# Two-layer pre-activation group-norm and 1x1-convolution stack, image-resident in SBUF, with hand-placed semaphores on five engines

A Trainium2 kernel in raw Bass, reviewed for correctness before it was run.

## The reference

~~~python
import numpy as np
import jax
import jax.numpy as jnp
def _softmax(x, axis=-1):
    return jax.nn.softmax(x, axis=axis)
def _gelu(x):
    return jax.nn.gelu(x, approximate=True)
def _silu(x):
    return jax.nn.silu(x)
def _sigmoid(x):
    return jax.nn.sigmoid(x)
def _layernorm(x, axis=-1, eps=1e-5):
    m = jnp.mean(x, axis=axis, keepdims=True)
    v = jnp.var(x, axis=axis, keepdims=True)
    return (x - m) / jnp.sqrt(v + eps)
def _scatter_add(tgt, idx, src, axis=0):
    return tgt.at[idx].add(src)
def _segment_sum(src, seg, n):
    return jax.ops.segment_sum(src, seg, n)
kernel_name = 'mk_conv_preact_d2_conv_nhwc512_5986df'
def setup_inputs(seed: int = 0):
    np.random.seed(seed)
    _w = jnp.asarray
    def _rec_inputs():
        import jax
        import jax.numpy as jnp
        _gk = jax.random.key(seed)
        x = -0.000125 + 0.9999 * jax.random.normal(jax.random.fold_in(_gk, 1), (8, 64, 128, 512), jnp.float32)
        return x
    x = _rec_inputs()
    def _L0_conv_setup():
        import jax, jax.numpy as jnp
        import numpy as np
        B, T1, T2, D, O = (8, 64, 128, 512, 512)
        key = jax.random.key(seed)
        k1, k2, k3 = jax.random.split(key, 3)
        X = jax.random.normal(k1, (B, T1, T2, D), dtype=jnp.float32)
        W = jax.random.normal(k2, (D, O), dtype=jnp.float32) * (1.0 / np.sqrt(D))
        b = jax.random.normal(k3, (O,), dtype=jnp.float32) * 0.01
        return {'X': X, 'W': W, 'b': b}
    _L0_conv_all = _L0_conv_setup()
    _L0_conv_in = {k: v for k, v in _L0_conv_all.items() if k in ('W', 'b', )}
    del _L0_conv_all
    def _L1_conv_setup():
        import jax, jax.numpy as jnp
        import numpy as np
        B, T1, T2, D, O = (8, 64, 128, 512, 512)
        key = jax.random.key(seed)
        k1, k2, k3 = jax.random.split(key, 3)
        X = jax.random.normal(k1, (B, T1, T2, D), dtype=jnp.float32)
        W = jax.random.normal(k2, (D, O), dtype=jnp.float32) * (1.0 / np.sqrt(D))
        b = jax.random.normal(k3, (O,), dtype=jnp.float32) * 0.01
        return {'X': X, 'W': W, 'b': b}
    _L1_conv_all = _L1_conv_setup()
    _L1_conv_in = {k: v for k, v in _L1_conv_all.items() if k in ('W', 'b', )}
    del _L1_conv_all
    return {
        "x": x,
        "L0_conv_W": _L0_conv_in["W"],
        "L0_conv_b": _L0_conv_in["b"],
        "L1_conv_W": _L1_conv_in["W"],
        "L1_conv_b": _L1_conv_in["b"],
    }
def reference(x, L0_conv_W, L0_conv_b, L1_conv_W, L1_conv_b):
    import jax
    import jax.numpy as jnp
    def _L0_conv_ref(X, W, b):
        import jax, jax.numpy as jnp
        import numpy as np
        B, T1, T2, D, O = (8, 64, 128, 512, 512)
        return jnp.tanh(jnp.einsum('btsd,do->btso', X, W) + b)
    def _L1_conv_ref(X, W, b):
        import jax, jax.numpy as jnp
        import numpy as np
        B, T1, T2, D, O = (8, 64, 128, 512, 512)
        return jnp.tanh(jnp.einsum('btsd,do->btso', X, W) + b)
    def _gn(v, G=32, eps=1e-5):
        B_, H_, W_, C_ = v.shape
        g = v.reshape(B_, H_, W_, G, C_ // G)
        m = jnp.mean(g, axis=(1, 2, 4), keepdims=True)
        s = jnp.var(g, axis=(1, 2, 4), keepdims=True)
        return ((g - m) / jnp.sqrt(s + eps)).reshape(v.shape)
    def _ln_c(v, eps=1e-6):
        m = jnp.mean(v, axis=-1, keepdims=True)
        s = jnp.var(v, axis=-1, keepdims=True)
        return (v - m) / jnp.sqrt(s + eps)
    def _ln_t(v, eps=1e-5):
        m = jnp.mean(v, axis=-1, keepdims=True)
        s = jnp.var(v, axis=-1, keepdims=True)
        return (v - m) / jnp.sqrt(s + eps)
    def _to_tokens(v):
        B_, H_, W_, C_ = v.shape
        return v.reshape(B_, H_ * W_, C_)
    def _from_tokens(t, like):
        return t.reshape(like.shape)
    x = x + _L0_conv_ref(_gn(x), L0_conv_W, L0_conv_b)
    x = x + _L1_conv_ref(_gn(x), L1_conv_W, L1_conv_b)
    return x
_drawn_inputs = setup_inputs
def setup_inputs(seed=0):
    import zlib
    import numpy as np
    out = dict(_drawn_inputs(seed))
    spreads = {}
    factors = {'L0_conv_b': 8.0, 'L1_conv_b': 8.0}
    for name, (base, spread) in spreads.items():
        noise = np.random.default_rng([zlib.crc32(name.encode()), seed]).standard_normal(out[name].shape)
        drawn = base * np.exp(spread * noise) if base else spread * noise
        out[name] = jnp.asarray(drawn.astype(out[name].dtype))
    for name, factor in factors.items():
        out[name] = (out[name] * factor).astype(out[name].dtype)
    return out
~~~

## The kernel

A first version; none has passed the check yet.

The kernel keeps one image resident, transposed to channels-by-tokens, in a 128 KiB ring, and runs both residual layers on it with split float32r matmuls (high and low parts). Group statistics come from `bn_stats`/`bn_aggr`, a block-averaging matmul across the 16 channels of each group, and a power of -0.5 on GpSimd. While layer 1 finishes with a chunk, its result is transposed and stored, and the same chunk of the next image is loaded into the freed ring slot. The last unit of each layer runs output-by-output, so that the next layer's or next image's statistics can be computed between its matmul steps.

~~~python
from contextlib import ExitStack
import concourse.bass as bass
from concourse import mybir
F32 = mybir.dt.float32
F32R = mybir.dt.float32r
ALU = mybir.AluOpType
ACT = mybir.ActivationFunctionType
P = 128
IMAGES, HEIGHT, WIDTH, CHANNELS = 8, 64, 128, 512
GROUPS = 32
PER_GROUP = CHANNELS // GROUPS
EPS = 1e-5
LAYERS = 2
TOKENS = HEIGHT * WIDTH
KT = CHANNELS // P
CHUNK = 512
CHUNKS = TOKENS // CHUNK
TB = CHUNK // P
UNITS = LAYERS * CHUNKS
LAST = CHUNKS - 1
STEPS = KT * KT
BN = 6
def preact_conv_stack(nc, x, w0, b0, w1, b1, out):
    x_rows = x.rearrange("n h w c -> n (h w) c").rearrange("n (p j t) c -> n j p t c", p=P, t=TB)
    out_rows = out.rearrange("n h w c -> n (h w) c").rearrange("n (p j t) c -> n j p t c", p=P, t=TB)
    with ExitStack() as ctx:
        def sb(name, shape, dt=F32):
            return ctx.enter_context(nc.sbuf_tensor(name, shape, dt))
        def psum(name, shape):
            return ctx.enter_context(nc.psum_tensor(name, shape, F32))
        def sem(name):
            return ctx.enter_context(nc.semaphore(name))
        ring = sb("ring", [P, CHUNKS, KT, CHUNK])
        w_hi = sb("w_hi", [P, LAYERS, KT, CHANNELS], F32R)
        w_lo = sb("w_lo", [P, LAYERS, KT, CHANNELS], F32R)
        x_hi = sb("x_hi", [P, KT, CHUNK], F32R)
        x_lo = sb("x_lo", [P, KT, CHUNK], F32R)
        xn = sb("xn", [P, 2, CHUNK])
        th = sb("th", [P, 2, CHUNK])
        y = sb("y", [P, KT, CHUNK])
        rows_in = sb("rows_in", [P, 2, TB, CHANNELS])
        rows_out = sb("rows_out", [P, 2, TB // 2, CHANNELS])
        bias = sb("bias", [P, LAYERS, KT])
        ident = sb("ident", [P, P])
        group_mean = sb("group_mean", [P, P])
        stats = sb("stats", [P, LAYERS, KT, CHUNKS * BN])
        agg = sb("agg", [P, KT, 2])
        mean = sb("mean", [P, KT])
        diff = sb("diff", [P, KT])
        spread = sb("spread", [P, KT])
        var_eps = sb("var_eps", [P, KT])
        power = sb("power", [P, 1])
        rstd = sb("rstd", [P, KT])
        w_raw = [y, rows_out[:, :, :, :].rearrange("p a t c -> p (a t) c")]
        acc = [psum(f"acc{o}", [P, CHUNK]) for o in range(KT)]
        turn_in = [psum(f"turn_in{i}", [P, CHUNK]) for i in range(2)]
        turn_out = psum("turn_out", [P, CHANNELS])
        small = psum("small", [P, CHUNK])
        zeroed = sem("zeroed")
        consts = sem("consts")
        w_come = [sem(f"w_come{l}") for l in range(LAYERS)]
        bias_come = sem("bias_come")
        w_high = sem("w_high")
        w_split = sem("w_split")
        rows_come = [sem(f"rows_come{i}") for i in range(2)]
        stored = [sem(f"stored{i}") for i in range(2)]
        turned_in = sem("turned_in")
        ring_filled = sem("ring_filled")
        turned_out = sem("turned_out")
        out_copied = sem("out_copied")
        xn_ready = sem("xn_ready")
        hi_ready = sem("hi_ready")
        lo_ready = sem("lo_ready")
        steps_done = sem("steps_done")
        tanh_done = sem("tanh_done")
        added = sem("added")
        stats_done = sem("stats_done")
        agg_ready = sem("agg_ready")
        mean_done = sem("mean_done")
        mean_kept = sem("mean_kept")
        diff_ready = sem("diff_ready")
        spread_ready = sem("spread_ready")
        spread_done = sem("spread_done")
        var_ready = sem("var_ready")
        rstd_ready = sem("rstd_ready")
        def used(u, k, by_output):
            return STEPS * u + ((KT - 1) * KT + k + 1 if by_output else KT * (k + 1))
        def summed(u, o, by_output):
            return STEPS * u + (KT * (o + 1) if by_output else (KT - 1) * KT + o + 1)
        block = ctx.enter_context(nc.Block())
        @block.sync
        def _(sp):
            def load(n, c, half, wait=True):
                if wait:
                    sp.wait_ge(turned_in, KT * (CHUNKS * n + c - 1))
                sp.dma_start(rows_in[:, half], x_rows[n, c]).then_inc(rows_come[half], 16)
            def store(n, c):
                for h in range(2):
                    sp.wait_ge(out_copied, TB * (CHUNKS * n + c) + 2 * h + 2)
                    sp.dma_start(out_rows[n, c, :, 2 * h:2 * h + 2], rows_out[:, h])\
                        .then_inc(stored[h], 16)
            for c in range(2):
                load(0, c, c, wait=False)
            for l, (w, b) in enumerate(((w0, b0), (w1, b1))):
                sp.dma_start(w_raw[l][:, :, :], w.rearrange("(k p) o -> p k o", p=P)).then_inc(w_come[l], 16)
                with nc.allow_non_contiguous_dma(reason="one bias value per partition"):
                    sp.dma_start(bias[:, l, :], b.rearrange("(o p) -> p o", p=P)).then_inc(bias_come, 16)
            with sp.Fori(1, CHUNKS // 2) as pair:
                for h in range(2):
                    load(0, 2 * pair + h, h)
            with sp.Fori(0, IMAGES - 1) as n:
                for c in range(2):
                    load(n + 1, c, c)
                with sp.Fori(0, CHUNKS // 2 - 1) as pair:
                    for h in range(2):
                        store(n, 2 * pair + h)
                        load(n + 1, 2 * pair + h + 2, h)
                for c in range(CHUNKS - 2, CHUNKS):
                    store(n, c)
            with sp.Fori(0, CHUNKS) as c:
                store(IMAGES - 1, c)
            for h in range(2):
                sp.wait_ge(stored[h], 16 * IMAGES * CHUNKS)
        @block.gpsimd
        def _(pool):
            pool.memset(ident[:, :], 0.0).then_inc(zeroed, 1)
            pool.memset(group_mean[:, :], 1.0 / PER_GROUP).then_inc(zeroed, 1)
            pool.memset(power[:, :], -0.5).then_inc(consts, 1)
            pool.wait_ge(zeroed, 2)
            pool.affine_select(out=ident[:, :], in_=ident[:, :], compare_op=ALU.not_equal, fill=1.0,
                               base=0, pattern=[[-1, P]], channel_multiplier=1).then_inc(consts, 1)
            blocks = group_mean[:, :].rearrange("p (g i) -> p g i", i=PER_GROUP)
            pool.affine_select(out=blocks, in_=blocks, compare_op=ALU.is_ge, fill=0.0, base=0,
                               pattern=[[-PER_GROUP, P // PER_GROUP], [0, PER_GROUP]],
                               channel_multiplier=1).then_inc(zeroed, 1)
            pool.wait_ge(zeroed, 3)
            pool.affine_select(out=blocks, in_=blocks, compare_op=ALU.is_ge, fill=0.0, base=PER_GROUP - 1,
                               pattern=[[PER_GROUP, P // PER_GROUP], [0, PER_GROUP]],
                               channel_multiplier=-1).then_inc(consts, 1)
            pool.wait_ge(consts, 1)
            with pool.Fori(0, IMAGES * LAYERS) as s:
                for k in range(KT):
                    pool.wait_ge(var_ready, KT * s + k + 1)
                    pool.tensor_tensor(rstd[:, k:k + 1], var_eps[:, k:k + 1], power[:, :], ALU.pow)\
                        .then_inc(rstd_ready, 1)
        @block.tensor
        def _(pe):
            def step(u, layer, by_output, s, first=False):
                o, k = divmod(s, KT) if by_output else (s % KT, s // KT)
                if (by_output and o == 0) or (not by_output and o == 0):
                    pe.wait_ge(lo_ready, KT * u + k + 1)
                if k == 0 and not first:
                    pe.wait_ge(tanh_done, KT * (u - 1) + o + 1)
                cols = slice(o * P, (o + 1) * P)
                pe.matmul(acc[o][:, :], w_lo[:, layer, k, cols], x_hi[:, k], start=(k == 0), stop=False)
                pe.matmul(acc[o][:, :], w_hi[:, layer, k, cols], x_lo[:, k], start=False, stop=False)
                pe.matmul(acc[o][:, :], w_hi[:, layer, k, cols], x_hi[:, k], start=False,
                          stop=(k == KT - 1)).then_inc(steps_done, 1)
            def bring_in(n, c, half, k, first=False):
                if k == 0:
                    pe.wait_ge(rows_come[half], 8 * (CHUNKS * n + c - half) + 16)
                if not first:
                    pe.wait_ge(ring_filled, KT * (CHUNKS * n + c) + k - 1)
                for t in range(TB):
                    mm = pe.transpose(turn_in[k % 2][:, t * P:(t + 1) * P],
                                      rows_in[:, half, t, k * P:(k + 1) * P], ident[:, :])
                mm.then_inc(turned_in, 1)
            def take_out(n, c, t):
                if t == 0:
                    pe.wait_ge(added, KT * (UNITS * n + CHUNKS + c + 1))
                pe.wait_ge(out_copied, TB * (CHUNKS * n + c) + t)
                for k in range(KT):
                    mm = pe.transpose(turn_out[:, k * P:(k + 1) * P], y[:, k, t * P:(t + 1) * P], ident[:, :])
                mm.then_inc(turned_out, 1)
            def mean_over_group(stage, k):
                pe.wait_ge(agg_ready, KT * stage + k + 1)
                pe.matmul(small[:, k:k + 1], group_mean[:, :], agg[:, k, 0:1], start=True, stop=True)\
                    .then_inc(mean_done, 1)
            def spread_over_group(stage, k):
                pe.wait_ge(spread_ready, KT * stage + k + 1)
                pe.matmul(small[:, KT + k:KT + k + 1], group_mean[:, :], spread[:, k:k + 1],
                          start=True, stop=True).then_inc(spread_done, 1)
            def unit(u, layer, by_output, between, first=False):
                for s in range(STEPS):
                    step(u, layer, by_output, s, first)
                    for what, *args in between.get(s, ()):
                        what(*args)
            def middle(n, layer, incoming):
                with pe.Fori(0, CHUNKS // 2 - 1) as pair:
                    for h in range(2):
                        j = 2 * pair + h + 1
                        c = j - 1
                        between = {}
                        if layer == 1:
                            between = {2 + 2 * t: [(take_out, n, c, t)] for t in range(TB)}
                            if incoming:
                                for k in range(KT):
                                    between[3 + 2 * k] = [(bring_in, n + 1, c, h, k)]
                        unit(UNITS * n + CHUNKS * layer + j, layer, False, between)
            def layer0_first(n, first=False):
                between = {}
                if not first:
                    stage = LAYERS * n
                    between = {2 + 2 * t: [(take_out, n - 1, LAST, t)] for t in range(TB)}
                    between[0] = [(spread_over_group, stage, 2)]
                    between[4].append((mean_over_group, stage, 3))
                    between[5] = [(spread_over_group, stage, 3)]
                unit(UNITS * n, 0, False, between, first)
            def layer0_rest(n):
                middle(n, 0, False)
                stage = LAYERS * n + 1
                unit(UNITS * n + LAST, 0, True,
                     {7: [(mean_over_group, stage, 0)], 8: [(spread_over_group, stage, 0)],
                      11: [(mean_over_group, stage, 1)], 12: [(spread_over_group, stage, 1)],
                      15: [(mean_over_group, stage, 2)]})
            def layer1(n, incoming):
                stage = LAYERS * n + 1
                unit(UNITS * n + CHUNKS, 1, False,
                     {0: [(spread_over_group, stage, 2)], 3: [(mean_over_group, stage, 3)],
                      4: [(spread_over_group, stage, 3)]})
                middle(n, 1, incoming)
                between = {2 + t: [(take_out, n, LAST - 1, t)] for t in range(TB)}
                if incoming:
                    stage = LAYERS * (n + 1)
                    between[5].append((bring_in, n + 1, LAST - 1, 0, 0))
                    between[6] = [(bring_in, n + 1, LAST - 1, 0, 1)]
                    between[7] = [(bring_in, n + 1, LAST - 1, 0, 2)]
                    between[8] = [(bring_in, n + 1, LAST - 1, 0, 3)]
                    between[9] = [(bring_in, n + 1, LAST, 1, 0)]
                    between[10] = [(bring_in, n + 1, LAST, 1, 1), (mean_over_group, stage, 0)]
                    between[11] = [(mean_over_group, stage, 1), (spread_over_group, stage, 0)]
                    between[12] = [(bring_in, n + 1, LAST, 1, 2), (spread_over_group, stage, 1)]
                    between[14] = [(bring_in, n + 1, LAST, 1, 3)]
                    between[15] = [(mean_over_group, stage, 2)]
                unit(UNITS * n + CHUNKS + LAST, 1, True, between)
            pe.wait_ge(consts, 3)
            for c in range(2):
                for k in range(KT):
                    bring_in(0, c, c, k, first=(c == 0 and k < 2))
            with pe.Fori(1, CHUNKS // 2) as pair:
                for h in range(2):
                    for k in range(KT):
                        bring_in(0, 2 * pair + h, h, k)
            for k in range(KT):
                mean_over_group(0, k)
                spread_over_group(0, k)
            pe.wait_ge(w_split, LAYERS)
            layer0_first(0, first=True)
            with pe.Fori(0, IMAGES - 1) as n:
                layer0_rest(n)
                layer1(n, True)
                layer0_first(n + 1)
            layer0_rest(IMAGES - 1)
            layer1(IMAGES - 1, False)
            for t in range(TB):
                take_out(IMAGES - 1, LAST, t)
        @block.scalar
        def _(act):
            def high(u, k, by_output, first=False):
                act.wait_ge(xn_ready, KT * u + k + 1)
                if not first:
                    act.wait_ge(steps_done, used(u - 1, k, by_output))
                act.activation(x_hi[:, k], xn[:, k % 2], ACT.Copy).then_inc(hi_ready, 1)
            def squash(u, layer, o, by_output):
                act.wait_ge(steps_done, summed(u, o, by_output))
                if by_output or o >= 2:
                    act.wait_ge(added, KT * u + o - 1)
                act.activation(th[:, o % 2], acc[o][:, :], ACT.Tanh, bias=bias[:, layer, o:o + 1])\
                    .then_inc(tanh_done, 1)
            def fill_ring(n, c, k, first=False):
                act.wait_ge(turned_in, KT * (CHUNKS * n + c) + k + 1)
                if not first:
                    act.wait_ge(added, KT * (UNITS * (n - 1) + CHUNKS + c) + k + 1)
                act.activation(ring[:, c, k], turn_in[k % 2][:, :], ACT.Copy).then_inc(ring_filled, 1)
            def copy_out(n, c, t):
                act.wait_ge(turned_out, TB * (CHUNKS * n + c) + t + 1)
                if t % 2 == 0:
                    act.wait_ge(stored[t // 2], 16 * (CHUNKS * n + c))
                act.activation(rows_out[:, t // 2, t % 2], turn_out[:, :], ACT.Copy).then_inc(out_copied, 1)
            def finish_last(u, layer):
                for o in range(KT - 1):
                    squash(u - 1, layer, o, False)
                high(u, KT - 1, False)
                squash(u - 1, layer, KT - 1, False)
            def middle(n, layer, incoming):
                def one(u, c):
                    finish_last(u, layer)
                    for k in range(KT - 1):
                        if layer == 1:
                            for t in ((0, 1), (2, 3), ())[k]:
                                copy_out(n, c, t)
                                if incoming:
                                    fill_ring(n + 1, c, t)
                        high(u + 1, k, False)
                with act.Fori(0, CHUNKS // 2 - 1) as pair:
                    for h in range(2):
                        one(UNITS * n + CHUNKS * layer + 2 * pair + h + 1, 2 * pair + h)
            def layer0_first(n, first=False):
                u = UNITS * n
                if not first:
                    for t in range(TB - 1):
                        copy_out(n - 1, LAST, t)
                high(u, KT - 1, True, first)
                if not first:
                    copy_out(n - 1, LAST, TB - 1)
                for k in range(KT - 1):
                    high(u + 1, k, False)
            def layer0_rest(n):
                middle(n, 0, False)
                u = UNITS * n + LAST
                finish_last(u, 0)
                squash(u, 0, 0, True)
                squash(u, 0, 1, True)
                squash(u, 0, 2, True)
                high(u + 1, 0, True)
                high(u + 1, 1, True)
                squash(u, 0, 3, True)
                high(u + 1, 2, True)
            def layer1(n, incoming):
                u = UNITS * n + CHUNKS
                high(u, KT - 1, True)
                for k in range(KT - 1):
                    high(u + 1, k, False)
                middle(n, 1, incoming)
                u = u + LAST
                finish_last(u, 1)
                copy_out(n, LAST - 1, 0)
                copy_out(n, LAST - 1, 1)
                squash(u, 1, 0, True)
                copy_out(n, LAST - 1, 2)
                copy_out(n, LAST - 1, 3)
                if incoming:
                    for k in range(3):
                        fill_ring(n + 1, LAST - 1, k)
                squash(u, 1, 1, True)
                if incoming:
                    fill_ring(n + 1, LAST - 1, 3)
                    fill_ring(n + 1, LAST, 0)
                    fill_ring(n + 1, LAST, 1)
                squash(u, 1, 2, True)
                if incoming:
                    high(u + 1, 0, True)
                    fill_ring(n + 1, LAST, 2)
                    high(u + 1, 1, True)
                squash(u, 1, 3, True)
                if incoming:
                    fill_ring(n + 1, LAST, 3)
                    high(u + 1, 2, True)
            act.wait_ge(bias_come, 16 * LAYERS)
            with act.Fori(0, CHUNKS) as c:
                for k in range(KT):
                    fill_ring(0, c, k, first=True)
            for k in range(KT - 1):
                high(0, k, True, first=True)
            layer0_first(0, first=True)
            with act.Fori(0, IMAGES - 1) as n:
                layer0_rest(n)
                layer1(n, True)
                layer0_first(n + 1)
            layer0_rest(IMAGES - 1)
            layer1(IMAGES - 1, False)
            for t in range(TB):
                copy_out(IMAGES - 1, LAST, t)
        @block.vector
        def _(dve):
            def normalize(u, chunk, k, first=False):
                if not first:
                    dve.wait_ge(hi_ready, KT * u + k - 1)
                dve.tensor_scalar(xn[:, k % 2], ring[:, chunk, k], mean[:, k:k + 1], rstd[:, k:k + 1],
                                  ALU.subtract, ALU.mult).then_inc(xn_ready, 1)
            def low(u, k):
                dve.wait_ge(hi_ready, KT * u + k + 1)
                dve.tensor_tensor(x_lo[:, k], xn[:, k % 2], x_hi[:, k].bitcast(F32), ALU.subtract)\
                    .then_inc(lo_ready, 1)
            def add(u, n, layer, chunk, o):
                dve.wait_ge(tanh_done, KT * u + o + 1)
                if layer == 0:
                    dve.tensor_tensor(ring[:, chunk, o], ring[:, chunk, o], th[:, o % 2], ALU.add)\
                        .then_inc(added, 1)
                else:
                    dve.wait_ge(turned_out, TB * (CHUNKS * n + chunk))
                    dve.tensor_tensor(y[:, o], ring[:, chunk, o], th[:, o % 2], ALU.add).then_inc(added, 1)
            def stats_of_sum(u, n, chunk, o):
                dve.wait_ge(added, KT * u + o + 1)
                dve.bn_stats(stats[:, 1, o, bass.ds(chunk * BN, BN)], ring[:, chunk, o]).then_inc(stats_done, 1)
            def stats_of_input(n, chunk, k):
                dve.wait_ge(ring_filled, KT * (CHUNKS * n + chunk) + k + 1)
                dve.bn_stats(stats[:, 0, k, bass.ds(chunk * BN, BN)], ring[:, chunk, k]).then_inc(stats_done, 1)
            def aggregate(stage, layer, k):
                dve.wait_ge(stats_done, KT * CHUNKS * stage + KT * LAST + k + 1)
                dve.bn_aggr(agg[:, k], stats[:, layer, k]).then_inc(agg_ready, 1)
            def group_mean_and_spread(stage, k):
                dve.wait_ge(mean_done, KT * stage + k + 1)
                dve.tensor_copy(mean[:, k:k + 1], small[:, k:k + 1]).then_inc(mean_kept, 1)
                dve.wait_ge(mean_kept, KT * stage + k + 1)
                dve.tensor_tensor(diff[:, k:k + 1], agg[:, k, 0:1], mean[:, k:k + 1], ALU.subtract)\
                    .then_inc(diff_ready, 1)
                dve.wait_ge(diff_ready, KT * stage + k + 1)
                dve.scalar_tensor_tensor(spread[:, k:k + 1], diff[:, k:k + 1], diff[:, k:k + 1],
                                         agg[:, k, 1:2], ALU.mult, ALU.add).then_inc(spread_ready, 1)
            def group_variance(stage, k):
                dve.wait_ge(spread_done, KT * stage + k + 1)
                dve.tensor_scalar(var_eps[:, k:k + 1], small[:, KT + k:KT + k + 1], EPS, None, ALU.add)\
                    .then_inc(var_ready, 1)
            def normalize_first(u, stage, k, first=False):
                dve.wait_ge(rstd_ready, KT * stage + k + 1)
                normalize(u, 0, k, first)
            def finish_last(u, n, layer, chunk):
                for o in range(KT):
                    add(u - 1, n, layer, chunk - 1, o)
                    if layer == 0:
                        stats_of_sum(u - 1, n, chunk - 1, o)
                    if o == 1:
                        low(u, KT - 1)
            def ahead(u, chunk, between=((), (), ())):
                normalize(u + 1, chunk + 1, 0)
                normalize(u + 1, chunk + 1, 1)
                for k in range(KT - 1):
                    low(u + 1, k)
                    for args in between[k]:
                        stats_of_input(*args)
                    if k + 2 < KT:
                        normalize(u + 1, chunk + 1, k + 2)
            def middle(n, layer, incoming):
                with dve.Fori(0, CHUNKS // 2 - 1) as pair:
                    for h in range(2):
                        c = 2 * pair + h + 1
                        u = UNITS * n + CHUNKS * layer + c
                        finish_last(u, n, layer, c)
                        if layer == 1 and incoming:
                            ahead(u, c, (((n + 1, c - 1, 0), (n + 1, c - 1, 1)),
                                         ((n + 1, c - 1, 2), (n + 1, c - 1, 3)), ()))
                        else:
                            ahead(u, c)
            def layer0_first(n):
                low(UNITS * n, KT - 1)
                ahead(UNITS * n, 0)
            def layer0_rest(n):
                middle(n, 0, False)
                u, stage = UNITS * n + LAST, LAYERS * n + 1
                finish_last(u, n, 0, LAST)
                for k in range(2):
                    add(u, n, 0, LAST, k)
                    stats_of_sum(u, n, LAST, k)
                    aggregate(stage, 1, k)
                    group_mean_and_spread(stage, k)
                    group_variance(stage, k)
                    normalize_first(u + 1, stage, k)
                add(u, n, 0, LAST, 2)
                stats_of_sum(u, n, LAST, 2)
                aggregate(stage, 1, 2)
                low(u + 1, 0)
                low(u + 1, 1)
                group_mean_and_spread(stage, 2)
                group_variance(stage, 2)
                normalize_first(u + 1, stage, 2)
                add(u, n, 0, LAST, 3)
                stats_of_sum(u, n, LAST, 3)
                aggregate(stage, 1, 3)
                low(u + 1, 2)
                group_mean_and_spread(stage, 3)
                group_variance(stage, 3)
                normalize_first(u + 1, stage, 3)
            def layer1(n, incoming):
                u = UNITS * n + CHUNKS
                low(u, KT - 1)
                ahead(u, 0)
                middle(n, 1, incoming)
                u, stage = u + LAST, LAYERS * (n + 1)
                finish_last(u, n, 1, LAST)
                add(u, n, 1, LAST, 0)
                if incoming:
                    for k in range(3):
                        stats_of_input(n + 1, LAST - 1, k)
                add(u, n, 1, LAST, 1)
                if incoming:
                    stats_of_input(n + 1, LAST - 1, 3)
                    for k in range(2):
                        stats_of_input(n + 1, LAST, k)
                        aggregate(stage, 0, k)
                    for k in range(2):
                        group_mean_and_spread(stage, k)
                    for k in range(2):
                        group_variance(stage, k)
                        normalize_first(u + 1, stage, k)
                add(u, n, 1, LAST, 2)
                if incoming:
                    low(u + 1, 0)
                    stats_of_input(n + 1, LAST, 2)
                    aggregate(stage, 0, 2)
                    low(u + 1, 1)
                add(u, n, 1, LAST, 3)
                if incoming:
                    group_mean_and_spread(stage, 2)
                    group_variance(stage, 2)
                    normalize_first(u + 1, stage, 2)
                    stats_of_input(n + 1, LAST, 3)
                    aggregate(stage, 0, 3)
                    low(u + 1, 2)
                    group_mean_and_spread(stage, 3)
                    group_variance(stage, 3)
                    normalize_first(u + 1, stage, 3)
            for l in range(LAYERS):
                dve.wait_ge(w_come[l], 16)
                dve.tensor_copy(w_hi[:, l], w_raw[l][:, :, :]).then_inc(w_high, 1)
                dve.wait_ge(w_high, l + 1)
                dve.tensor_tensor(w_lo[:, l], w_raw[l][:, :, :], w_hi[:, l].bitcast(F32), ALU.subtract)\
                    .then_inc(w_split, 1)
            with dve.Fori(0, CHUNKS) as c:
                for k in range(KT):
                    stats_of_input(0, c, k)
            for k in range(KT):
                aggregate(0, 0, k)
                group_mean_and_spread(0, k)
                group_variance(0, k)
            normalize_first(0, 0, 0, first=True)
            normalize_first(0, 0, 1, first=True)
            low(0, 0)
            normalize_first(0, 0, 2)
            low(0, 1)
            normalize_first(0, 0, 3)
            low(0, 2)
            layer0_first(0)
            with dve.Fori(0, IMAGES - 1) as n:
                layer0_rest(n)
                layer1(n, True)
                layer0_first(n + 1)
            layer0_rest(IMAGES - 1)
            layer1(IMAGES - 1, False)
def kernel(**inputs):
    import numpy as _np
    import concourse.bacc as _bacc
    from concourse import mybir as _mybir
    from concourse.bass_utils import run_bass_kernel_spmd as _run
    nc = _bacc.Bacc("TRN2", target_bir_lowering=False, num_devices=1, dynamic_dma_scratch_size=1024)
    arrays, args = {}, []
    for name in ("x", "L0_conv_W", "L0_conv_b", "L1_conv_W", "L1_conv_b"):
        a = _np.ascontiguousarray(inputs[name])
        arrays[f"in_{name}"] = a
        args.append(nc.dram_tensor(f"in_{name}", a.shape, _mybir.dt.from_np(a.dtype), kind="ExternalInput").ap())
    shape = (IMAGES, HEIGHT, WIDTH, CHANNELS)
    args.append(nc.dram_tensor("out", shape, _mybir.dt.float32, kind="ExternalOutput").ap())
    preact_conv_stack(nc, *args)
    result = _run(nc, [arrays], core_ids=[0])
    return result.results[0]["out"]
~~~

## The check

The check is the build for the chip, then a run in the instruction-level simulator with its race detector on. The run must end, and the outputs must be finite and agree with the reference within bounds. The ways it can end:

A. it passes
B. a data race: two accesses to the same memory (SBUF, PSUM or DRAM) that nothing orders, a PSUM bank conflict among them
C. a semaphore race: a wait that different increments can meet, or an increment or clear that is not ordered with a wait and can change what the wait sees
D. deadlock or hang: instructions wait on each other for ever, whether the build finds the cycle, the simulator stops, or the run times out
E. NaN or inf turns up in an output or on the way
F. wrong values: finite, but they differ from the reference by more than the check allows
G. a read of memory that was never written or still holds another tile's data, or an access out of bounds
H. the build refuses the kernel: no space, an operand or instruction that the hardware rules do not allow, or a check of the builder such as low-precision accumulation
I. the chip stops the program with an error

## The review, before the run

**Space.** The SBUF tensors total about 225.4 KB per partition: ring 131072, weights 32768, `rows_in` 16384, the rest smaller. That is under 229376 minus the 1024-byte scratch. PSUM is four `acc`, two `turn_in`, `turn_out` and `small`, exactly eight banks.

**Load and store.**
- `rows_in` reload waits `KT * (CHUNKS * n + c - 1)`, so chunk c-2 has been transposed. `rows_come` expects 16 per load of that half, which matches.
- `rows_out` reuse waits `stored[t // 2] >= 16 * (CHUNKS * n + c)`. Only one DMA is in flight per semaphore, except `bias_come`, which waits for the full total.
- `y` and `rows_out` double as weight staging. The split precedes any other use, through DVE order and `w_split`.

**Main pipeline.**
- `used` and `summed` match both step orders. `x_lo` is protected through `hi_ready`, which follows `steps_done`.
- `acc[o]` waits on `tanh_done`. `turn_in` waits on the fill two back, and `turn_out` waits on `out_copied`.
- `th` reuse for o < 2 in a k-ordered unit has no direct wait. The intervening `high(u+1, ...)` needs an `xn_ready` that follows all four adds, so it is closed.
- `xn` reuse waits on the `high` two back, and `low` precedes in DVE order.
- Ring refill waits on layer 1's `added` for that chunk and k.

**Deadlock.** The last layer-1 unit was traced with `incoming`. Fills of chunk 15 need `add(u, ..., k)`, which needs `tanh` after steps 4, 8, 12 and 16. No PE wait placed between those steps depends on a later step. Layer 0's last unit and the hand-over to the next image also drain. `rstd_ready` counts 16 stages, the same as DVE produces.

**Semaphores.** Each has one incrementing engine or non-overlapping DMAs, except `bias_come`, which waits for the full total. `wait_ge(consts, 1)` relies on Pool order, where `power` comes first.

**Numerics.** The group variance is the mean of (channel mean − group mean)² + channel variance, over equal counts. The epsilon is right. Three float32r products recover near-fp32 accuracy.

**Least trusted: the single bank `small`.** All eight statistics columns live in it. PE writes `small[:, k]` and `small[:, KT + k]`; DVE reads them in `tensor_copy(mean...)` and `group_variance`. The Trainium skill's "PSUM — Partial Sum Buffer" page says engines must be kept apart by bank and 32-partition quadrant, and that disjoint columns still collide.

At startup and in `layer0_rest` the order is serial. `aggregate(k+1)` follows `group_variance(k)` on DVE, so PE's wait on `agg_ready` covers every earlier read.

`layer1(n, True)` breaks that. DVE issues `aggregate(stage, 0, 0)` and `aggregate(stage, 0, 1)`, then `group_mean_and_spread` for both k, and only then the variances. PE runs `mean(0)` after step 10, `mean(1)` and `spread(0)` after step 11, and `spread(1)` after step 12. With stage 2 (n = 0):

- `mean(1)` waits only for `agg_ready >= 10`. That increment precedes DVE's copy of `small[:, 0]`, which waits only for `mean_done >= 9`. Nothing orders PE's write of column 1 with that read.
- `spread(0)` waits `spread_ready >= 9`. DVE's next read, the copy of `small[:, 1]`, waits `mean_done >= 10`, already given. Both can start right after the same DVE instruction.
- `spread(1)` waits `spread_ready >= 10`, while `group_variance(stage, 0)` reads `small[:, KT]` after `spread_done >= 9`. These are also unordered.

All 128 partitions take part, so every quadrant overlaps. The columns differ, so the values would survive a purely address-based view. Under a bank rule this is an unordered PE write against a DVE read. The triggers coincide closely, so it is likely a real overlap in time as well. It first occurs at the end of image 0's layer 1.

Smaller doubts are the flat 96-wide input to `bn_aggr` and `pow` in a GpSimd `tensor_tensor`.

Chances: A 13%, B 71%, C 3%, D 3%, E 1%, F 3%, G 1%, H 4%, I 1%.

Forecast: B

## The result

The version failed with a data race.

~~~text
RaceCondition: Single-core race (core 0)
WRITE(xn) without proper synchronization with prior op READ(xn) which is DVE instruction #91, but this WRITE is only synchronized with DVE instructions through #89.
Prior Instruction I-3503 : DVE TensorTensor wait:S[hi_ready]>=1 out=[dt.float32r@x_lo_set:[[2048, 128], [1, 512]]] in=[dt.float32@xn_set:[[1024, 128], [1, 512]], dt.float32@x_hi_set:[[2048, 128], [1, 512]]] op=AluOpType.subtract  update:S[lo_ready]++1
Current Instruction I-3506 : DVE TensorScalarPtr wait:S[hi_ready]>=1 out=[dt.float32@xn_set:[[1024, 128], [1, 512]]] in=[dt.float32@ring_set+1024:[[32768, 128], [1, 512]], dt.float32@mean_set+2:[[4, 128], [1, 1]], dt.float32@rstd_set+2:[[4, 128], [1, 1]]] op0=AluOpType.subtract reverse0=False op1=AluOpType.mult reverse1=False apply_transpose=False is_tensor_scalar_addr=False is_scalar_tensor_tensor=False is_tensor_tensor_scan=False negate_second_output=False  update:S[xn_ready]++1
~~~

## The repair

A later version passed the same check. Against the failing version:

~~~diff
--- before.py
+++ after.py
@@ -174,6 +174,7 @@
                 mm.then_inc(turned_out, 1)
             def mean_over_group(stage, k):
                 pe.wait_ge(agg_ready, KT * stage + k + 1)
+                pe.wait_ge(var_ready, KT * stage + k)
                 pe.matmul(small[:, k:k + 1], group_mean[:, :], agg[:, k, 0:1], start=True, stop=True)\
                     .then_inc(mean_done, 1)
             def spread_over_group(stage, k):
@@ -228,8 +229,9 @@
                     between[8] = [(bring_in, n + 1, LAST - 1, 0, 3)]
                     between[9] = [(bring_in, n + 1, LAST, 1, 0)]
                     between[10] = [(bring_in, n + 1, LAST, 1, 1), (mean_over_group, stage, 0)]
-                    between[11] = [(mean_over_group, stage, 1), (spread_over_group, stage, 0)]
-                    between[12] = [(bring_in, n + 1, LAST, 1, 2), (spread_over_group, stage, 1)]
+                    between[11] = [(spread_over_group, stage, 0)]
+                    between[12] = [(bring_in, n + 1, LAST, 1, 2), (mean_over_group, stage, 1)]
+                    between[13] = [(spread_over_group, stage, 1)]
                     between[14] = [(bring_in, n + 1, LAST, 1, 3)]
                     between[15] = [(mean_over_group, stage, 2)]
                 unit(UNITS * n + CHUNKS + LAST, 1, True, between)
@@ -365,7 +367,7 @@
         def _(dve):
             def normalize(u, chunk, k, first=False):
                 if not first:
-                    dve.wait_ge(hi_ready, KT * u + k - 1)
+                    dve.wait_ge(lo_ready, KT * u + k - 1)
                 dve.tensor_scalar(xn[:, k % 2], ring[:, chunk, k], mean[:, k:k + 1], rstd[:, k:k + 1],
                                   ALU.subtract, ALU.mult).then_inc(xn_ready, 1)
             def low(u, k):
@@ -387,7 +389,7 @@
                 dve.wait_ge(ring_filled, KT * (CHUNKS * n + chunk) + k + 1)
                 dve.bn_stats(stats[:, 0, k, bass.ds(chunk * BN, BN)], ring[:, chunk, k]).then_inc(stats_done, 1)
             def aggregate(stage, layer, k):
-                dve.wait_ge(stats_done, KT * CHUNKS * stage + KT * LAST + k + 1)
+                dve.drain()
                 dve.bn_aggr(agg[:, k], stats[:, layer, k]).then_inc(agg_ready, 1)
             def group_mean_and_spread(stage, k):
                 dve.wait_ge(mean_done, KT * stage + k + 1)
@@ -480,7 +482,6 @@
                         aggregate(stage, 0, k)
                     for k in range(2):
                         group_mean_and_spread(stage, k)
-                    for k in range(2):
                         group_variance(stage, k)
                         normalize_first(u + 1, stage, k)
                 add(u, n, 1, LAST, 2)
~~~

## Which parts matter

Each of these was run through the same check:

- the repair without its part at lines 390 to 390 (from `dve.wait_ge(stats_done, KT * CHUNKS * stage + KT * LAST + k + 1)`) of the failing version: passed the check
- only the part of the repair at lines 368 to 368 (from `dve.wait_ge(hi_ready, KT * u + k - 1)`) of the failing version: failed with a data race ("PsumBankConflict: PSUM bank conflict (core 0): PE WRITE(small) and the earlier DVE READ(small) both use PSUM bank 7, partitions 0-31, and nothing orders them: the earlier instruction is DVE instruction #619 and engine PE is only synchronized with DVE instructions through #618. Two engines may not access one 2048-byte PSUM bank within the same 32-partition quadrant at the same time, reads included and whether or not their bytes overlap (here partitions 0-127 on DVE and 0-127 on PE): the bank is one single-ported RAM per partition and the hardware does not")
- the repair without its part at lines 177 to 177 (from `pe.matmul(small[:, k:k + 1], group_mean[:, :], agg[:, k, 0:1], start=T`) of the failing version: failed with a data race ("PsumBankConflict: PSUM bank conflict (core 0): DVE READ(small) and the earlier PE WRITE(small) both use PSUM bank 7, partitions 0-31, and nothing orders them: the earlier instruction is PE instruction #2294 and engine DVE is only synchronized with PE instructions through #2286. Two engines may not access one 2048-byte PSUM bank within the same 32-partition quadrant at the same time, reads included and whether or not their bytes overlap (here partitions 0-127 on PE and 0-127 on DVE): the bank is one single-ported RAM per partition and the hardware does no")
- the repair without its part at lines 231 to 232 (from `between[11] = [(mean_over_group, stage, 1), (spread_over_group, stage,`) of the failing version: deadlocked ("DeadlockException: Deadlock detected! / simulate(): machine quiescent with 15 timeline(s) still parked — deadlock: /   core 0 I-1363: parked on DeviceAcquire { device: Engine { engine: PE, component: WAIT_STAGE }, role: OTHER, parts: DeviceParts { mask: 65535, mode: 0 } }")
- the repair without its part at lines 483 to 483 (from `for k in range(2):`) of the failing version: deadlocked ("DeadlockException: Deadlock detected! / simulate(): machine quiescent with 30 timeline(s) still parked — deadlock: /   core 0 I-1378: parked on DeviceAcquire { device: Engine { engine: PE, component: WAIT_STAGE }, role: OTHER, parts: DeviceParts { mask: 65535, mode: 0 } }")
- only the part of the repair at lines 177 to 177 (from `pe.matmul(small[:, k:k + 1], group_mean[:, :], agg[:, k, 0:1], start=T`) of the failing version: failed with a data race, as before

## Why

**The fault.** `xn` has two slots, chosen by `xn[:, k % 2]`. Each slot has two readers: `high` on the Scalar engine, and `low` on the Vector engine. `normalize` refills a slot behind this wait (`normalize_first` adds one on `rstd_ready`, which at startup covers no reader of `xn`):

`dve.wait_ge(hi_ready, KT * u + k - 1)`

That count shows that `high` for k-2 has read the slot. It says nothing about `low` for k-2, which starts from the same `hi_ready` value.

**Events.** At startup the Vector engine runs `normalize_first(0, 0, 0, first=True)`, `normalize_first(0, 0, 1, first=True)`, `low(0, 0)` and `normalize_first(0, 0, 2)`.
- `low(0, 0)` waits `hi_ready` >= 1 and reads slot 0.
- `normalize` with k = 2 waits 0 + 2 - 1 = 1, which is already met, and writes slot 0.
- The message agrees: both instructions carry `wait:S[hi_ready]>=1`, and the writer's `ring_set+1024` and `mean_set+2` mean k = 2.

**Its numbers.** Count Vector instructions from 1, leaving out waits and loop control. Weights give 4, input statistics 64, and four aggregations with mean, spread and variance 20, which makes 88. The two `normalize` calls are #89 and #90, and `low(0, 0)` is #91. `hi_ready` reaches 1 through `high(0, 0)`, which follows #89. Hence "only synchronized with DVE instructions through #89". `ahead` repeats the same order in later units; the run stopped before reaching them.

**The part that removes it.** The wait becomes `dve.wait_ge(lo_ready, KT * u + k - 1)`. `low(u, k - 2)` raises `lo_ready` to exactly that value, and for k = 0 and 1 the arithmetic names the previous unit's `low`. Since `low` itself waits for `high`, both readers are covered. This is a real ordering and does not merely silence the check. The run with only the part at 177 still failed with the first race. The repair without the part at 368 was not run.

**A second, independent race.** With only that part applied, the check stops on bank 7, `small`. Continuing the same count through image 0, #618 is the second aggregation in `layer1(n, True)` and #619 is the copy of `small[:, 0]` into `mean`. The Tensor engine's write is `mean_over_group(stage, 1)`, with stage 2. It waited only for `agg_ready` >= 10, which #618 supplies.

Three parts cure this together.
- `pe.wait_ge(var_ready, KT * stage + k)` holds each mean matmul until the previous k's variance has been read. Without it, counting Tensor instructions the same way makes #2294 `mean_over_group(stage, 1)` and #2286 `spread_over_group(stage, 0)`. The read of `group_variance(stage, 0)` is then ordered only after #2286.
- The new `between` lists are needed by that wait. In the old list, mean 1 stands before spread 0 on the Tensor engine. Mean 1 waits `var_ready` >= 9, variance 0 on the Vector engine waits for spread 0, and spread 0 is behind mean 1. That run deadlocked.
- Removing the second `for k in range(2):` is needed too. In the old order, `group_mean_and_spread(stage, 1)` stands before `group_variance(stage, 0)`. It waits for mean 1, which waits for that variance. That run deadlocked as well.

**Unrelated.** `dve.drain()` in `aggregate`, in place of the `stats_done` wait, has no part in either cure: the repair without it passed.

## On a chip

For the reported race, harm is not shown: the Trainium skill's "VectorE: DVE Perf Modes" page measures stale data for an unguarded read after a write on this engine, but gives no measurement of a write after a read, as here. The second race, on `small`, is a real danger: the skill's "PSUM — Partial Sum Buffer" page reports that two engines overlapping in one bank and quadrant raise `PSUM_COLLISION` and can return wrong data, disjoint columns included.

## The review in hindsight

The letter was right, but the place where the check stopped first was passed as safe. The step was: "`xn` reuse waits on the `high` two back, and `low` precedes in DVE order." It assumed that an earlier instruction on the Vector engine has finished reading before a later one writes.

The code gave reason to doubt that before any run. The same engine waits on its own semaphores elsewhere, there before reading what it has just written: `mean_kept`, `diff_ready`, `w_high`, `stats_done` in `aggregate`, and `added` in `stats_of_sum`. `lo_ready` already existed, and the wait in `normalize` used the very threshold that `low` had just passed. Putting numbers to k = 2 gives 1 on both lines.

The place named as least trusted was a true fault as well. The run with only the `xn` wait repaired stopped on `small`, and the count puts it at the pair in the review's first bullet: mean 1 against the copy of `small[:, 0]`. The run without the `var_ready` wait hit another unordered pair in the same bank, variance 0 against mean 1. That analysis was sound; it found the second failure, not the first.

## What to carry to other kernels

When a buffer slot has readers on two engines, check that the wait before its refill covers both, including a reader on the engine that does the refilling; the check did not accept program order as completion. Compare the wait's count with the count the last reader itself waited for: if both are on one semaphore and equal, the wait does not show that this reader has finished. When engines share a PSUM bank, order each engine's accesses against the other engines' accesses to the same bank and quadrant, reads against reads included, and trace a new wait through both engines' code order, since it can turn the race into a deadlock.
